# A change to a kernel

A Trainium2 kernel in Tile for eight cores. Each change is traced through the code before it is run; then its result is given, and at the end why.

## The inputs

From the reference program:

~~~python
kernel_name = 'mk_macaron_d1_jaxref_r8_251d3d'
~~~

The reference program's inputs, by name, type and shape, before any split over the cores:

~~~text
L0_attn_x: bfloat16 [4, 1024, 128]
L0_attn_w_attn: bfloat16 [384, 128]
L0_attn_b_attn: bfloat16 [384]
L0_attn_la_attn: bfloat16 [32, 128]
L0_attn_lb_attn: bfloat16 [384, 32]
L0_attn_w_proj: bfloat16 [128, 128]
L0_attn_b_proj: bfloat16 [128]
L0_attn_la_proj: bfloat16 [32, 128]
L0_attn_lb_proj: bfloat16 [128, 32]
L0_ffn_wg_red: bfloat16 [16, 128]
L0_ffn_wg: bfloat16 [8, 16]
L0_ffn_w1: bfloat16 [8, 128, 512]
L0_ffn_b1: bfloat16 [8, 512]
L0_ffn_w2: bfloat16 [8, 512, 128]
L0_ffn_b2: bfloat16 [8, 128]
~~~

## The kernel

This version passes the check below.

~~~python
import numpy as np
from concourse import mybir, bass
import concourse.replica_groups as rg
from concourse.libnrt import PhysicalAddress
BF = mybir.dt.bfloat16
F32 = mybir.dt.float32
I32 = mybir.dt.int32
AF = mybir.ActivationFunctionType
OP = mybir.AluOpType
AX = mybir.AxisListType
POOL = mybir.EngineType.Pool
PE = mybir.EngineType.PE
ACT = mybir.EngineType.Activation
NE = 8
SC = 1.0 / np.sqrt(8.0)
def input_shard_spec():
    return {"L0_attn_x": (("core_a", "core_b"), None, None)}
def _route(arm, rank):
    base = arm.logical - arm.logical % 8
    ph = rg.logical_to_physical_core_id(base + rank, arm.node_id_4)
    pa = PhysicalAddress.from_phys(ph, node_id=arm.node_id_4)
    return dict(pid=pa.pnc, routing_id=pa.rid, dma_engine_mask=rg.get_dma_mask_from_physical(int(arm) % 128, ph))
def kernel(tc, ins, outs):
    nc = tc.nc
    I = {k.replace("L0_", ""): v for k, v in ins.items()}
    with (
        tc.sbuf_pool(name="cst", bufs=1) as cst,
        tc.sbuf_pool(name="wk", bufs=2) as wk,
        tc.sbuf_pool(name="pp", bufs=10) as pp,
        tc.psum_pool(name="psS", bufs=2) as psS,
        tc.psum_pool(name="psY", bufs=2) as psY,
        tc.psum_pool(name="psM", bufs=2) as psM,
    ):
        def mf32(nm):
            return psM.tile([128, 512], F32, name=nm, tag="M")
        def mbf(nm):
            return psM.tile([128, 1024], BF, name=nm, tag="M")
        identf = cst.tile([128, 128], F32, name="identf")
        nc.gpsimd.memset(identf[:], 1.0)
        nc.gpsimd.affine_select(out=identf[:], in_=identf[:], pattern=[[1, 128]], base=0, channel_multiplier=-1, compare_op=OP.is_equal, fill=0.0)
        ident = cst.tile([128, 128], BF, name="ident")
        nc.gpsimd.tensor_copy(ident[:], identf[:])
        Tb = cst.tile([128, 128], BF, name="Tb")
        nc.gpsimd.affine_select(out=Tb[:], in_=identf[:], pattern=[[0, 128]], base=-127, channel_multiplier=1, compare_op=OP.not_equal, fill=-1.0)
        mhalf = cst.tile([128, 2], F32, name="mhalf")
        nc.vector.memset(mhalf[:], -0.5)
        zz = cst.tile([128, 512], BF, name="zz")
        nc.vector.memset(zz[:], 0.0)
        pid = nc.sync.partition_id()
        par = nc.sync.snap(pid % 2)
        xb = cst.tile([128, 4, 128], BF, name="xb")
        xv = I["attn_x"][0].rearrange("(t i two) c -> i t two c", two=2, i=128)
        w1s = cst.tile([128, NE, 512], BF, name="w1s")
        w1p = cst.tile([128, NE, 512], BF, name="w1p")
        w2s = cst.tile([128, NE, 4, 128], BF, name="w2s")
        wgr = cst.tile([16, 128], BF, name="wgr")
        wgs = cst.tile([NE, 16], BF, name="wgs")
        b2s = cst.tile([NE, 128], BF, name="b2s")
        def ldw1(eng, e):
            eng.dma_start(out=w1s[:, e:e + 2], in_=I["ffn_w1"][e:e + 2].rearrange("e c h -> c e h"))
        nc.sync.dma_start(out=xb[:, 0:2], in_=xv[:, 0:2, bass.ds(par, 1), :])
        ldw1(nc.scalar, 0)
        nc.scalar.dma_start(out=wgs[:], in_=I["ffn_wg"][:, :])
        nc.scalar.dma_start(out=wgr[:], in_=I["ffn_wg_red"][:, :])
        nc.sync.dma_start(out=xb[:, 2:4], in_=xv[:, 2:4, bass.ds(par, 1), :])
        for e in range(2, NE, 2):
            ldw1(nc.sync, e)
        for e in range(0, NE, 2):
            nc.sync.dma_start(out=w2s[:, e:e + 2], in_=I["ffn_w2"][e:e + 2].rearrange("e (p j) c -> p e (j c)", p=128).rearrange("p e (j c) -> p e j c", c=128))
        misc = np.zeros((128, 4 + 32 + 2), np.float32)
        for j in range(4):
            misc[:, j] = (np.arange(128) // 8) % 4 == j
        misc[:, 4:36] = np.tile(np.arange(8, 0, -1), 4)[None, :]
        misc[:, 36:38] = 1.0
        misc[1, 36] = 0.0
        misc_d = nc.inline_tensor(misc, "c_misc")
        misc = cst.tile([128, 36], F32, name="misc")
        wat = cst.tile([128, 3, 128], BF, name="wat")
        lbt = cst.tile([128, 3, 32], BF, name="lbt")
        la = cst.tile([32, 128], BF, name="la")
        wpt = cst.tile([128, 128], BF, name="wpt")
        lbp = cst.tile([128, 32], BF, name="lbp")
        lap = cst.tile([32, 128], BF, name="lap")
        bat = cst.tile([1, 384], BF, name="bat")
        bpr = cst.tile([1, 128], BF, name="bpr")
        v0 = cst.tile([128, 1], F32, name="v0")
        nc.gpsimd.dma_start(out=w1p[127:128], in_=I["ffn_b1"][:, :].unsqueeze(0))
        nc.gpsimd.dma_start(out=misc[:], in_=misc_d[:, 0:36])
        nc.gpsimd.dma_start(out=b2s[:], in_=I["ffn_b2"][:, :])
        nc.gpsimd.dma_start(out=la[:], in_=I["attn_la_attn"][:, :])
        nc.gpsimd.dma_start(out=bat[:], in_=I["attn_b_attn"][:].unsqueeze(0))
        nc.gpsimd.dma_start(out=lap[:], in_=I["attn_la_proj"][:, :])
        nc.gpsimd.dma_start(out=bpr[:], in_=I["attn_b_proj"][:].unsqueeze(0))
        nc.sync.dma_start(out=wat[:], in_=I["attn_w_attn"].rearrange("(a p) c -> p a c", p=128))
        nc.sync.dma_start(out=lbt[:], in_=I["attn_lb_attn"].rearrange("(a p) c -> p a c", p=128))
        nc.sync.dma_start(out=wpt[:], in_=I["attn_w_proj"][:, :])
        nc.sync.dma_start(out=lbp[:], in_=I["attn_lb_proj"][:, :])
        nc.sync.dma_start(out=v0[:], in_=misc_d[:, 36:38][:, bass.ds(par, 1)])
        onesb = cst.tile([1, 128], BF, name="onesb")
        nc.vector.memset(onesb[:], 1.0)
        xnf = []
        for a in range(4):
            t_ = cst.tile([128, 2, 128], BF, name=f"xnf{a}")
            nc.vector.memset(t_[:, :, 127:128], 1.0)
            xnf.append(t_)
        rev = misc[:, 4:36].rearrange("p (t e) -> p t e", t=4)
        vs = cst.tile([128, 8, 16, 9], BF, name="vs")
        nc.vector.memset(vs[:], 1.0)
        xpeer = cst.tile([128, 520], BF, name="xpeer")
        nc.vector.memset(xpeer[:], 0)
        gath = cst.tile([128, 4, 4, 2, 128], BF, name="gath")
        nc.vector.memset(gath[:], 0)
        nc.scalar.preload_act_table(AF.Gelu)
        pz = psM.tile([128, 512], F32, name="pz", tag="M")
        for _ in range(9):
            nc.tensor.matmul(pz[:], lhsT=zz[:, 0:128], rhs=zz[:], start=True, stop=True, skip_group_check=True)
        def warm(n):
            for _ in range(n):
                nc.tensor.matmul(pz[:], lhsT=zz[:, 0:128], rhs=zz[:], start=True, stop=True, skip_group_check=True)
        def w1prep(e):
            pu = psS.tile([128, 2, 512], F32, name="puw", tag="S")
            for k in range(2):
                nc.tensor.matmul(pu[:, k], lhsT=Tb[:], rhs=w1s[:, e + k], start=True, stop=True, skip_group_check=True)
            nc.scalar.activation(w1p[0:127, e:e + 2], pu[0:127], AF.Copy)
        wc = cst.tile([128, 8], F32, name="wc")
        def gate_w():
            wsq = cst.tile([NE, 16], F32, name="wsq")
            nc.vector.tensor_mul(wsq[:], wgs[:], wgs[:])
            wss = cst.tile([NE, 1], F32, name="wss")
            nc.vector.tensor_reduce(out=wss[:], in_=wsq[:], axis=AX.X, op=OP.add)
            nc.vector.tensor_scalar_max(wss[:], wss[:], 1e-8)
            nc.gpsimd.tensor_tensor(out=wss[:], in0=wss[:], in1=mhalf[0:NE, 0:1], op=OP.pow)
            wrs = wss[:]
            wrm = cst.tile([16, 1], F32, name="wrm")
            nc.vector.tensor_reduce(out=wrm[:], in_=wgr[:], axis=AX.X, op=OP.add)
            nc.vector.tensor_scalar_mul(wrm[:], wrm[:], 1.0 / 128)
            wgrf = cst.tile([16, 128], F32, name="wgrf")
            nc.vector.tensor_scalar(out=wgrf[:], in0=wgr[:], scalar1=wrm[:], scalar2=None, op0=OP.subtract)
            wgf = cst.tile([NE, 16], F32, name="wgf")
            nc.vector.tensor_scalar_mul(wgf[:], wgs[:], wrs)
            yield
            psw = mf32("psw")
            nc.tensor.transpose(psw[0:16, 0:8], wgf[:], identf[0:8, 0:8])
            wgT = cst.tile([16, 8], F32, name="wgT")
            nc.vector.tensor_copy(wgT[:], psw[0:16, 0:8])
            yield
            nc.tensor.matmul(psw[:, 8:16], lhsT=wgrf[:], rhs=wgT[:], start=True, stop=True)
            nc.vector.tensor_copy(wc[:], psw[:, 8:16])
        def ln(xf, h, nm, dst, ncol, res, gap=0):
            st = wk.tile([128, 2, 6], F32, name="st" + nm)
            mv = wk.tile([128, 2, 2], F32, name="mv" + nm)
            for k in range(2):
                nc.vector.bn_stats(out=st[:, k], in_=xf[:, 2 * h + k])
                nc.vector.bn_aggr(out=mv[:, k], in_=st[:, k])
            yt = wk.tile([128, 2], F32, name="rs" + nm)
            nc.gpsimd.tensor_scalar(out=yt[:], in0=mv[:, :, 1], scalar1=1e-5, scalar2=None, op0=OP.add)
            nc.gpsimd.tensor_tensor(out=yt[:], in0=yt[:], in1=mhalf[:], op=OP.pow)
            y = yt[:]
            for k in range(2):
                nc.vector.tensor_scalar(out=dst[:, k, 0:ncol], in0=xf[:, 2 * h + k, 0:ncol], scalar1=mv[:, k, 0:1], scalar2=y[:, k:k + 1], op0=OP.subtract, op1=OP.mult)
            res["rs"] = y
            for _ in range(gap):
                yield
            ptr = mbf("ptr")
            for k in range(2):
                nc.tensor.transpose(ptr[:, 128 * k:128 * k + 128], dst[:, k], ident[:])
            xnT = wk.tile([128, 256], BF, name="xnT" + nm)
            nc.vector.tensor_copy(xnT[:], ptr[:, 0:256])
            res["xnT"] = xnT
        def gating(xf, ts, nm, bf, rss, ress):
            n = len(ts)
            xTs = []
            for a in range(0, n, 2):
                pt = mbf("ptx") if bf else mf32("ptx")
                for k in range(2):
                    nc.tensor.transpose(pt[:, 128 * k:128 * k + 128], xf[:, ts[a + k]], (ident if bf else identf)[:])
                xT = wk.tile([128, 256], F32, name=f"xT{a}" + nm)
                nc.vector.tensor_copy(xT[:], pt[:, 0:256])
                xTs.append(xT)
            yield
            plg = mf32("plg")
            for a in range(n):
                nc.tensor.matmul(plg[:, 8 * a:8 * a + 8], lhsT=xTs[a // 2][:, 128 * (a % 2):128 * (a % 2) + 128], rhs=wc[:], start=True, stop=True, skip_group_check=True)
            pl = plg[:, 0:8 * n].rearrange("p (t e) -> p t e", t=n)
            bc = [128, n, NE]
            mx = wk.tile([128, n], F32, name="mx" + nm)
            nc.vector.tensor_reduce(out=mx[:], in_=pl, axis=AX.X, op=OP.max)
            d = wk.tile(bc, F32, name="d" + nm)
            nc.vector.tensor_sub(d[:], pl, mx[:].unsqueeze(2).to_broadcast(bc))
            eq = wk.tile(bc, F32, name="eq" + nm)
            nc.vector.scalar_tensor_tensor(out=eq[:], in0=d[:], scalar=0.0, in1=rev[:, 0:n], op0=OP.is_equal, op1=OP.mult)
            ds = wk.tile(bc, F32, name="ds" + nm)
            for a, rs in enumerate(r_["rs"] for r_ in rss):
                nc.vector.tensor_mul(ds[:, 2 * a:2 * a + 2], d[:, 2 * a:2 * a + 2], rs.unsqueeze(2).to_broadcast([128, 2, NE]))
            m2 = wk.tile([128, n], F32, name="m2" + nm)
            nc.vector.tensor_reduce(out=m2[:], in_=eq[:], axis=AX.X, op=OP.max)
            oh = wk.tile(bc, BF, name="oh" + nm)
            nc.vector.tensor_tensor(out=oh[:], in0=eq[:], in1=m2[:].unsqueeze(2).to_broadcast(bc), op=OP.is_equal)
            yield
            yield
            th = wk.tile(bc, F32, name="th" + nm)
            nc.scalar.activation(th[:], ds[:], AF.Tanh, scale=0.5)
            pot = mbf("pot")
            for a in range(n):
                nc.tensor.transpose(pot[0:8, 128 * a:128 * a + 128], oh[:, a], ident[:])
            ohT = wk.tile([8, 128 * n], BF, name="ohT" + nm)
            nc.vector.tensor_copy(ohT[:], pot[0:8, 0:128 * n])
            nc.vector.tensor_scalar(out=th[:], in0=th[:], scalar1=-1.0, scalar2=1.0, op0=OP.mult, op1=OP.add)
            nc.vector.reciprocal(th[:], th[:])
            sm = wk.tile([128, n], F32, name="sm" + nm)
            nc.vector.tensor_reduce(out=sm[:], in_=th[:], axis=AX.X, op=OP.add)
            nc.vector.tensor_scalar(out=sm[:], in0=sm[:], scalar1=4.0, scalar2=-16.0, op0=OP.mult, op1=OP.add)
            nc.vector.reciprocal(sm[:], sm[:])
            fac = wk.tile(bc, F32, name="fac" + nm)
            nc.vector.tensor_mul(fac[:], oh[:], sm[:].unsqueeze(2).to_broadcast(bc))
            yield
            pb = mf32("pb")
            acc = wk.tile([128, n, 128], F32, name="acc" + nm)
            for a in range(n):
                nc.tensor.matmul(pb[:, 128 * a:128 * a + 128], lhsT=ohT[:, 128 * a:128 * a + 128], rhs=b2s[:], start=True, stop=True, skip_group_check=True)
            for a in range(n):
                nc.vector.scalar_tensor_tensor(out=acc[:, a], in0=pb[:, 128 * a:128 * a + 128], scalar=sm[:, a:a + 1], in1=xf[:, ts[a]], op0=OP.mult, op1=OP.add)
            for a, res in enumerate(ress):
                res["acc"] = acc[:, 2 * a:2 * a + 2]
                res["fac"] = fac[:, 2 * a:2 * a + 2]
        def ffn_main(res, xo_of, hook):
            hhs = {}
            def up(e):
                pu = psS.tile([128, 2, 512], F32, name="pu", tag="S")
                for jj in range(4):
                    nc.tensor.matmul(pu[:, jj // 2, 256 * (jj % 2):256 * (jj % 2) + 256], lhsT=w1p[:, e].rearrange("c (p j) -> c j p", j=4)[:, jj], rhs=res["xnT"][:], start=True, stop=True, skip_group_check=True)
                hh = wk.tile([128, 4, 256], BF, name="hh", tag="hh", bufs=4)
                nc.scalar.activation(hh[:], pu[:].rearrange("p a (b c) -> p (a b) c", b=2), AF.Gelu)
                hhs[e] = hh
            up(0)
            pend = []
            for e in range(NE):
                if e + 1 < NE:
                    up(e + 1)
                hh = hhs[e]
                po = psY.tile([128, 2, 128], F32, name="po", tag="Y")
                for k in range(2):
                    for jj in range(4):
                        nc.tensor.matmul(po[:, k], lhsT=hh[:, jj, 128 * k:128 * k + 128], rhs=w2s[:, e, jj], start=(jj == 0), stop=(jj == 3), skip_group_check=True)
                    pend.append((e, k, po))
                hook(e)
                if "fac" in res:
                    for e_, k, po_ in pend:
                        fac, acc = res["fac"], res["acc"]
                        nc.vector.scalar_tensor_tensor(out=acc[:, k] if e_ < NE - 1 else xo_of(k), in0=po_[:, k], scalar=fac[:, k, e_:e_ + 1], in1=acc[:, k], op0=OP.mult, op1=OP.add)
                    pend = []
        def fold(wsrc, n, lbsrc, lasrc, dst):
            ptr = mbf("ptrw")
            for a in range(n):
                nc.tensor.transpose(ptr[0:32, 128 * a:128 * a + 128], lbsrc[:, a], ident[:])
            lbT = wk.tile([32, 384], BF, name="lbT")
            nc.scalar.activation(lbT[:, 0:128 * n], ptr[0:32, 0:128 * n], AF.Copy, scale=0.5)
            yield
            pf = mf32("pf")
            for a in range(n):
                nc.tensor.matmul(pf[:, 128 * a:128 * a + 128], lhsT=wsrc[:, a], rhs=ident[:], start=True, stop=False, skip_group_check=True)
                nc.tensor.matmul(pf[:, 128 * a:128 * a + 128], lhsT=lasrc[:], rhs=lbT[:, 128 * a:128 * a + 128], start=False, stop=True, skip_group_check=True)
            nc.scalar.activation(dst, pf[:, 0:128 * n], AF.Copy)
        AT = cst.tile([128, 384], BF, name="AT")
        PT = cst.tile([128, 128], BF, name="PT")
        bqc = cst.tile([128, 2], F32, name="bqc")
        bbc = cst.tile([128, 128], F32, name="bbc")
        def attn_prep():
            yield from fold(wat, 3, lbt, la, AT[:])
            yield
            yield from fold(wpt[:].unsqueeze(1), 1, lbp[:].unsqueeze(1), lap, PT[:])
            yield
            pbq = mf32("pbq")
            for a, s in enumerate((0, 256)):
                nc.tensor.matmul(pbq[:, a:a + 1], lhsT=bat[:, s:s + 128], rhs=onesb[:, 0:1], start=True, stop=True, skip_group_check=True)
            nc.vector.tensor_copy(bqc[:], pbq[:, 0:2])
            bvc = cst.tile([128, 1], BF, name="bvc")
            nc.vector.tensor_copy(bvc[:], bqc[:, 1:2])
            yield
            nc.tensor.matmul(pbq[0:1, 128:256], lhsT=bvc[:], rhs=PT[:], start=True, stop=True, skip_group_check=True)
            pbv = cst.tile([1, 128], BF, name="pbv")
            nc.vector.tensor_copy(pbv[:], pbq[0:1, 128:256])
            yield
            nc.tensor.matmul(pbq[:, 256:384], lhsT=onesb[:], rhs=bpr[:], start=True, stop=False, skip_group_check=True)
            nc.tensor.matmul(pbq[:, 256:384], lhsT=onesb[:], rhs=pbv[:], start=False, stop=True, skip_group_check=True)
            nc.vector.tensor_copy(bbc[:], pbq[:, 256:384])
        x1 = cst.tile([128, 4, 128], F32, name="x1")
        x1b = cst.tile([128, 4, 128], F32, name="x1b")
        x2 = cst.tile([128, 4, 128], F32, name="x2")
        xall = cst.tile([128, 8, 64, 2], BF, name="xall")
        qm = [cst.tile([128, 4, 256], BF, name=f"qm{h}") for h in range(2)]
        kT = [cst.tile([128, 4, 128], BF, name=f"kT{h}") for h in range(2)]
        def run(g):
            for _ in g:
                pass
        class Q:
            def __init__(self, *g):
                self.g = list(g)
            def step(self, n=1):
                for _ in range(n):
                    while self.g:
                        try:
                            next(self.g[0])
                            break
                        except StopIteration:
                            self.g.pop(0)
            def drain(self):
                while self.g:
                    self.step()
        def wait(n):
            for _ in range(n):
                yield
        with tc.collective(replica_groups=[list(range(8))], shared_outs=[xpeer[:], gath[:]], sems=4) as cc:
            def lnb(h, gap):
                xn = wk.tile([128, 2, 128], BF, name="xnb")
                res = {}
                yield from ln(x1, h, "b", xn, 128, res, gap)
                xnT = res["xnT"]
                for arm in tc.SwitchCoreId([POOL], n=128):
                    sh = arm.logical % 2
                    cc.remote_dma(xpeer[:, 256 * h + sh:256 * h + sh + 256], xnT[:], remote_sem=cc.sems[h], **_route(arm, (arm.logical % 8) ^ 1))
                cc.wait_inc(cc.sems[h], 16, acquire=[xpeer[:, 256 * h:256 * h + 257]])
                nc.vector.tensor_copy(xall[:, 4 * h:4 * h + 4, :, 0], xnT[:].rearrange("p (m i) -> p m i", m=4))
                yield
                pq = mf32("pq")
                nc.tensor.matmul(pq[:, 0:256], lhsT=AT[:, 0:128], rhs=xnT[:], start=True, stop=True)
                qf = wk.tile([128, 256], BF, name="qf")
                nc.vector.tensor_scalar_add(qf[:], pq[:, 0:256], bqc[:, 0:1])
                for jj in range(4):
                    nc.vector.tensor_scalar_mul(qm[h][:, jj], qf[:], misc[:, jj:jj + 1])
                nc.gpsimd.tensor_add(x1b[:, 2 * h:2 * h + 2], x1[:, 2 * h:2 * h + 2], bbc[:].unsqueeze(1).to_broadcast([128, 2, 128]))
                yield
            def kv(h):
                nc.vector.tensor_copy(xall[:, 4 * h:4 * h + 4, :, 1], xpeer[:, 256 * h:256 * h + 256].rearrange("p (m i) -> p m i", m=4))
                pk = mf32("pk")
                nc.tensor.matmul(pk[:], lhsT=AT[:, 128:256], rhs=xall[:, 4 * h:4 * h + 4].rearrange("p m i s -> p (m i s)"), start=True, stop=True)
                if h == 0:
                    nc.scalar.activation(kT[h][:].rearrange("p m i -> p (m i)"), pk[:], AF.Copy)
                else:
                    nc.vector.tensor_copy(kT[h][:].rearrange("p m i -> p (m i)"), pk[:])
                pv_ = mf32("pv")
                for k in range(4):
                    nc.tensor.matmul(pv_[:, 128 * k:128 * k + 128], lhsT=xall[:, 4 * h + k].rearrange("p i s -> p (i s)"), rhs=AT[:, 256:384], start=True, stop=True, skip_group_check=True)
                nc.vector.tensor_copy(vs[:, 4 * h:4 * h + 4, :, 0:8], pv_[:].rearrange("p (m h d) -> p m h d", m=4, h=16))
                if h == 0:
                    nc.vector.tensor_scalar_mul(vs[:, 0], vs[:, 0], v0[:])
                yield
            def attn(h, hook):
                ya = psY.tile([128, 2, 16, 9], F32, name="ya", tag="Y")
                b0 = 4 * h
                def piece(S, b, off, r, jj, m):
                    q0 = max(0, 64 * (m - b0))
                    n = 256 - q0
                    nc.tensor.matmul(S[:, b, off:off + n], lhsT=kT[m // 4][32 * r:32 * r + 32, m % 4], rhs=qm[h][32 * r:32 * r + 32, jj, q0:256], start=True, stop=True, skip_group_check=True)
                    return off + n
                def causal(ap, n):
                    nc.gpsimd.affine_select(out=ap, in_=ap, pattern=[[0, n], [2, 64]], base=1, channel_multiplier=-1, compare_op=OP.is_ge, fill=0.0)
                loc = {}
                def shared(rp):
                    S = psS.tile([128, 2, 512], F32, name="S", tag="S")
                    P = pp.tile([128, 2, 512], BF, name="Psh", tag="Psh", bufs=2)
                    for jj in range(4):
                        for b, r in enumerate(rp):
                            piece(S, b, 128 * jj, r, jj, b0 + 2)
                            loc[(r, jj, b0 + 2)] = (P, b, 128 * jj)
                    nc.scalar.activation(P[:], S[:], AF.Exp, scale=SC)
                    causal(P[:].rearrange("p b (j i) -> p (b j) i", j=4)[:, :, 0:64], 8)
                def tile_(rp, jj, ms):
                    S = psS.tile([128, 2, 512], F32, name="S", tag="S")
                    P = pp.tile([128, 2, 512], BF, name="P", tag="P")
                    offs = [0, 0]
                    for m in ms:
                        for b, r in enumerate(rp):
                            loc[(r, jj, m)] = (P, b, offs[b])
                            offs[b] = piece(S, b, offs[b], r, jj, m)
                    nc.scalar.activation(P[:], S[:], AF.Exp, scale=SC)
                    if ms[0] == b0:
                        for off in (0, 256, 448):
                            causal(P[:, :, off:off + 64], 2)
                def pvs(keys):
                    full, part = [], []
                    for r, jj, m in keys:
                        Pt, b, off = loc[(r, jj, m)]
                        hd = 4 * r + jj
                        for u in range(2):
                            q0 = 128 * u - max(0, 64 * (m - b0))
                            if q0 >= 0:
                                full.append((ya[:, u, hd], Pt[:, b, off + q0:off + q0 + 128], vs[:, m, hd]))
                            elif q0 == -64:
                                part.append((ya[64:128, u, hd], Pt[:, b, off:off + 64], vs[:, m, hd]))
                    for dst, lhsT, rhs in full + part:
                        nc.tensor.matmul(dst, lhsT=lhsT, rhs=rhs, start=False, stop=True, skip_group_check=True)
                nc.tensor.matmul(ya[:].rearrange("p u h d -> p (u h d)"), lhsT=zz[:, 0:128], rhs=zz[:, 0:288], start=True, stop=True, skip_group_check=True)
                steps = []
                for rp in ((0, 1), (2, 3)):
                    steps.append((lambda rp=rp: shared(rp), [(r, jj, b0 + 2) for jj in range(4) for r in rp]))
                    for jj in range(4):
                        for ms in ([[0, 1], [2, 3]] if h else []) + [[b0, b0 + 1, b0 + 3]]:
                            steps.append((lambda rp=rp, jj=jj, ms=ms: tile_(rp, jj, ms), [(r, jj, m) for m in ms for r in rp]))
                LAG = 2
                for n_, (f, _) in enumerate(steps):
                    f()
                    if n_ >= LAG:
                        pvs(steps[n_ - LAG][1])
                    hook(n_)
                for n_ in range(len(steps) - LAG, len(steps)):
                    pvs(steps[n_][1])
                return ya
            def proj(h, ya):
                rec = wk.tile([128, 2, 16], F32, name="rec")
                nc.vector.reciprocal(rec[:], ya[:, :, :, 8])
                yb = wk.tile([128, 2, 128], BF, name="yb")
                nc.vector.tensor_mul(yb[:].rearrange("p u (h d) -> p (u h) d", h=16), ya[:, :, :, 0:8].rearrange("p u h d -> p (u h) d"), rec[:].rearrange("p u h -> p (u h)").unsqueeze(2).to_broadcast([128, 32, 8]))
                yield
                pyt = mbf("pyt")
                for u in range(2):
                    nc.tensor.transpose(pyt[:, 128 * u:128 * u + 128], yb[:, u], ident[:])
                yT = wk.tile([128, 256], BF, name="yT")
                nc.vector.tensor_copy(yT[:], pyt[:, 0:256])
                yield
                pw = mf32("pw")
                for u in range(2):
                    nc.tensor.matmul(pw[:, 128 * u:128 * u + 128], lhsT=yT[:, 128 * u:128 * u + 128], rhs=PT[:], start=True, stop=True, skip_group_check=True)
                nc.vector.tensor_add(x2[:, 2 * h:2 * h + 2].rearrange("p t c -> p (t c)"), pw[:, 0:256], x1b[:, 2 * h:2 * h + 2].rearrange("p t c -> p (t c)"))
            def send(h):
                for arm in tc.SwitchCoreId([POOL], n=128):
                    r = arm.logical % 8
                    if r != 0:
                        for t in (2 * h, 2 * h + 1):
                            cc.remote_dma(gath[:, r // 2, t, r % 2], gath[:, 0, t, 0], remote_sem=cc.sems[2 + h], **_route(arm, 0))
                    else:
                        tot = 0
                        for k in range(1, 8):
                            s = rg.logical_to_physical_core_id(arm.logical + k, arm.node_id_4)
                            tot += 2 * bin(rg.get_dma_mask_from_physical(s, int(arm) % 128)).count("1")
                        cc.wait_inc(cc.sems[2 + h], tot, acquire=[gath[:, :, 2 * h:2 * h + 2]])
                for b in range(4):
                    o = outs[0][b].rearrange("(t i two) c -> i t (two c)", two=2, i=128)[:, 2 * h:2 * h + 2]
                    (nc.sync, nc.scalar)[b % 2].dma_start(out=o, in_=gath[:, b, 2 * h:2 * h + 2].rearrange("p t s c -> p t (s c)"))
            R = [{} for _ in range(4)]
            def gating_l(h):
                yield from gating(x2, [2 * h, 2 * h + 1], f"c{h}", False, [R[2 + h]], [R[2 + h]])
            def main():
                q = Q(lnb(1, 4), kv(1))
                ya0 = attn(0, lambda n: q.step() if n >= 1 else None)
                q.drain()
                q = Q(proj(0, ya0), ln(x2, 0, "c0", xnf[2], 127, R[2], 3), wait(1), gating_l(0))
                ya1 = attn(1, lambda n: q.step() if n >= 2 else None)
                q.drain()
                q = Q(proj(1, ya1), ln(x2, 1, "c1", xnf[3], 127, R[3], 2), gating_l(1))
                ffn_main(R[2], lambda k: gath[:, 0, k, 0], lambda e: q.step())
                q.drain()
                send(0)
                ffn_main(R[3], lambda k: gath[:, 0, 2 + k, 0], lambda e: None)
                send(1)
            with tc.manual_schedule(engines={PE, ACT}):
                lna = ln(xb, 0, "a0", xnf[0], 127, R[0], 1)
                next(lna)
                gw = gate_w()
                next(gw)
                warm(8)
                w1prep(0)
                warm(2)
                w1prep(2)
                run(lna)
            with tc.manual_schedule(engines={ACT}):
                q = Q(gw, ln(xb, 1, "a1", xnf[1], 127, R[1]), gating(xb, [0, 1, 2, 3], "a", True, [R[0], R[1]], [R[0], R[1]]), attn_prep())
                def hook_a(e):
                    q.step(2 if e == 0 else 1)
                    if e in (0, 1):
                        w1prep(4 + 2 * e)
                ffn_main(R[0], lambda k: x1[:, k], hook_a)
                q.drain()
                q = Q(lnb(0, 1), wait(2), kv(0))
                ffn_main(R[1], lambda k: x1[:, 2 + k], lambda e: q.step(1) if e > 1 else None)
                q.drain()
                main()
~~~

## The check

Each version is built for the chip and then run in the instruction-level simulator with its race detector on. The run must end, and the outputs must be finite and agree with the reference within bounds. A version can fail by a data race, a semaphore race, a deadlock, NaN or inf, wrong values, a read of memory that it has not written, or a refusal by the build. The simulator fills memory that was never written with NaN and refuses most reads of bytes that still belong to an earlier tile. Tile gives a tile its slot at its first write; tiles of one tag take their slots in the order in which the code first writes them, while other ready work may be reordered; a deadlock over slots is found when the kernel is built.

## Change 1, to the kernel above

~~~diff
--- before.py
+++ after.py
@@ -1,3 +1,4 @@
+from contextlib import nullcontext
 import numpy as np
 from concourse import mybir, bass
 import concourse.replica_groups as rg
@@ -35,46 +36,19 @@
             return psM.tile([128, 512], F32, name=nm, tag="M")
         def mbf(nm):
             return psM.tile([128, 1024], BF, name=nm, tag="M")
+        MAN = {PE, ACT, POOL, mybir.EngineType.DVE, mybir.EngineType.SP}
         identf = cst.tile([128, 128], F32, name="identf")
-        nc.gpsimd.memset(identf[:], 1.0)
-        nc.gpsimd.affine_select(out=identf[:], in_=identf[:], pattern=[[1, 128]], base=0, channel_multiplier=-1, compare_op=OP.is_equal, fill=0.0)
         ident = cst.tile([128, 128], BF, name="ident")
-        nc.gpsimd.tensor_copy(ident[:], identf[:])
         Tb = cst.tile([128, 128], BF, name="Tb")
-        nc.gpsimd.affine_select(out=Tb[:], in_=identf[:], pattern=[[0, 128]], base=-127, channel_multiplier=1, compare_op=OP.not_equal, fill=-1.0)
         mhalf = cst.tile([128, 2], F32, name="mhalf")
-        nc.vector.memset(mhalf[:], -0.5)
         zz = cst.tile([128, 512], BF, name="zz")
-        nc.vector.memset(zz[:], 0.0)
-        pid = nc.sync.partition_id()
-        par = nc.sync.snap(pid % 2)
         xb = cst.tile([128, 4, 128], BF, name="xb")
-        xv = I["attn_x"][0].rearrange("(t i two) c -> i t two c", two=2, i=128)
         w1s = cst.tile([128, NE, 512], BF, name="w1s")
         w1p = cst.tile([128, NE, 512], BF, name="w1p")
         w2s = cst.tile([128, NE, 4, 128], BF, name="w2s")
         wgr = cst.tile([16, 128], BF, name="wgr")
         wgs = cst.tile([NE, 16], BF, name="wgs")
         b2s = cst.tile([NE, 128], BF, name="b2s")
-        def ldw1(eng, e):
-            eng.dma_start(out=w1s[:, e:e + 2], in_=I["ffn_w1"][e:e + 2].rearrange("e c h -> c e h"))
-        nc.sync.dma_start(out=xb[:, 0:2], in_=xv[:, 0:2, bass.ds(par, 1), :])
-        ldw1(nc.scalar, 0)
-        nc.scalar.dma_start(out=wgs[:], in_=I["ffn_wg"][:, :])
-        nc.scalar.dma_start(out=wgr[:], in_=I["ffn_wg_red"][:, :])
-        nc.sync.dma_start(out=xb[:, 2:4], in_=xv[:, 2:4, bass.ds(par, 1), :])
-        for e in range(2, NE, 2):
-            ldw1(nc.sync, e)
-        for e in range(0, NE, 2):
-            nc.sync.dma_start(out=w2s[:, e:e + 2], in_=I["ffn_w2"][e:e + 2].rearrange("e (p j) c -> p e (j c)", p=128).rearrange("p e (j c) -> p e j c", c=128))
-        misc = np.zeros((128, 4 + 32 + 2), np.float32)
-        for j in range(4):
-            misc[:, j] = (np.arange(128) // 8) % 4 == j
-        misc[:, 4:36] = np.tile(np.arange(8, 0, -1), 4)[None, :]
-        misc[:, 36:38] = 1.0
-        misc[1, 36] = 0.0
-        misc_d = nc.inline_tensor(misc, "c_misc")
-        misc = cst.tile([128, 36], F32, name="misc")
         wat = cst.tile([128, 3, 128], BF, name="wat")
         lbt = cst.tile([128, 3, 32], BF, name="lbt")
         la = cst.tile([32, 128], BF, name="la")
@@ -84,39 +58,59 @@
         bat = cst.tile([1, 384], BF, name="bat")
         bpr = cst.tile([1, 128], BF, name="bpr")
         v0 = cst.tile([128, 1], F32, name="v0")
-        nc.gpsimd.dma_start(out=w1p[127:128], in_=I["ffn_b1"][:, :].unsqueeze(0))
-        nc.gpsimd.dma_start(out=misc[:], in_=misc_d[:, 0:36])
-        nc.gpsimd.dma_start(out=b2s[:], in_=I["ffn_b2"][:, :])
-        nc.gpsimd.dma_start(out=la[:], in_=I["attn_la_attn"][:, :])
-        nc.gpsimd.dma_start(out=bat[:], in_=I["attn_b_attn"][:].unsqueeze(0))
-        nc.gpsimd.dma_start(out=lap[:], in_=I["attn_la_proj"][:, :])
-        nc.gpsimd.dma_start(out=bpr[:], in_=I["attn_b_proj"][:].unsqueeze(0))
-        nc.sync.dma_start(out=wat[:], in_=I["attn_w_attn"].rearrange("(a p) c -> p a c", p=128))
-        nc.sync.dma_start(out=lbt[:], in_=I["attn_lb_attn"].rearrange("(a p) c -> p a c", p=128))
-        nc.sync.dma_start(out=wpt[:], in_=I["attn_w_proj"][:, :])
-        nc.sync.dma_start(out=lbp[:], in_=I["attn_lb_proj"][:, :])
-        nc.sync.dma_start(out=v0[:], in_=misc_d[:, 36:38][:, bass.ds(par, 1)])
         onesb = cst.tile([1, 128], BF, name="onesb")
-        nc.vector.memset(onesb[:], 1.0)
-        xnf = []
-        for a in range(4):
-            t_ = cst.tile([128, 2, 128], BF, name=f"xnf{a}")
-            nc.vector.memset(t_[:, :, 127:128], 1.0)
-            xnf.append(t_)
+        vs = cst.tile([128, 8, 16, 9], BF, name="vs")
+        xpeer = cst.tile([128, 520], BF, name="xpeer")
+        gath = cst.tile([128, 4, 4, 2, 128], BF, name="gath")
+        xnf = [cst.tile([128, 2, 128], BF, name=f"xnf{a}") for a in range(4)]
+        misc = np.zeros((128, 4 + 32 + 2), np.float32)
+        for j in range(4):
+            misc[:, j] = (np.arange(128) // 8) % 4 == j
+        misc[:, 4:36] = np.tile(np.arange(8, 0, -1), 4)[None, :]
+        misc[:, 36:38] = 1.0
+        misc[1, 36] = 0.0
+        misc_d = nc.inline_tensor(misc, "c_misc")
+        misc = cst.tile([128, 36], F32, name="misc")
         rev = misc[:, 4:36].rearrange("p (t e) -> p t e", t=4)
-        vs = cst.tile([128, 8, 16, 9], BF, name="vs")
-        nc.vector.memset(vs[:], 1.0)
-        xpeer = cst.tile([128, 520], BF, name="xpeer")
-        nc.vector.memset(xpeer[:], 0)
-        gath = cst.tile([128, 4, 4, 2, 128], BF, name="gath")
-        nc.vector.memset(gath[:], 0)
-        nc.scalar.preload_act_table(AF.Gelu)
         pz = psM.tile([128, 512], F32, name="pz", tag="M")
-        for _ in range(9):
-            nc.tensor.matmul(pz[:], lhsT=zz[:, 0:128], rhs=zz[:], start=True, stop=True, skip_group_check=True)
         def warm(n):
             for _ in range(n):
                 nc.tensor.matmul(pz[:], lhsT=zz[:, 0:128], rhs=zz[:], start=True, stop=True, skip_group_check=True)
+        def ldw1(eng, e):
+            eng.dma_start(out=w1s[:, e:e + 2], in_=I["ffn_w1"][e:e + 2].rearrange("e c h -> c e h"))
+        def setup():
+            pid = nc.sync.partition_id()
+            par = nc.sync.snap(pid % 2)
+            xv = I["attn_x"][0].rearrange("(t i two) c -> i t two c", two=2, i=128)
+            nc.sync.dma_start(out=xb[:, 0:2], in_=xv[:, 0:2, bass.ds(par, 1), :])
+            ldw1(nc.scalar, 0)
+            nc.scalar.dma_start(out=wgs[:], in_=I["ffn_wg"][:, :])
+            nc.scalar.dma_start(out=wgr[:], in_=I["ffn_wg_red"][:, :])
+            nc.scalar.dma_start(out=misc[:], in_=misc_d[:, 0:36])
+            nc.sync.dma_start(out=xb[:, 2:4], in_=xv[:, 2:4, bass.ds(par, 1), :])
+            for e in range(2, NE, 2):
+                ldw1(nc.sync, e)
+            for e in range(0, NE, 2):
+                nc.sync.dma_start(out=w2s[:, e:e + 2], in_=I["ffn_w2"][e:e + 2].rearrange("e (p j) c -> p e (j c)", p=128).rearrange("p e (j c) -> p e j c", c=128))
+            nc.sync.dma_start(out=wat[:], in_=I["attn_w_attn"].rearrange("(a p) c -> p a c", p=128))
+            nc.sync.dma_start(out=lbt[:], in_=I["attn_lb_attn"].rearrange("(a p) c -> p a c", p=128))
+            nc.sync.dma_start(out=wpt[:], in_=I["attn_w_proj"][:, :])
+            nc.sync.dma_start(out=lbp[:], in_=I["attn_lb_proj"][:, :])
+            nc.sync.dma_start(out=v0[:], in_=misc_d[:, 36:38][:, bass.ds(par, 1)])
+            nc.gpsimd.memset(identf[:], 1.0)
+            nc.gpsimd.affine_select(out=identf[:], in_=identf[:], pattern=[[1, 128]], base=0, channel_multiplier=-1, compare_op=OP.is_equal, fill=0.0)
+            nc.gpsimd.affine_select(out=Tb[:], in_=identf[:], pattern=[[0, 128]], base=-127, channel_multiplier=1, compare_op=OP.not_equal, fill=-1.0)
+            nc.gpsimd.tensor_copy(ident[:], identf[:])
+            nc.gpsimd.dma_start(out=w1p[127:128], in_=I["ffn_b1"][:, :].unsqueeze(0))
+            nc.gpsimd.dma_start(out=b2s[:], in_=I["ffn_b2"][:, :])
+            nc.vector.memset(zz[:], 0.0)
+            nc.vector.memset(mhalf[:], -0.5)
+            nc.vector.memset(onesb[:], 1.0)
+            for a in range(4):
+                nc.vector.memset(xnf[a][:, :, 127:128], 1.0)
+            nc.vector.memset(xpeer[:], 0)
+            nc.vector.memset(gath[:], 0)
+            nc.scalar.preload_act_table(AF.Gelu)
         def w1prep(e):
             pu = psS.tile([128, 2, 512], F32, name="puw", tag="S")
             for k in range(2):
@@ -294,13 +288,15 @@
             for _ in g:
                 pass
         class Q:
-            def __init__(self, *g):
+            def __init__(self, *g, urgent=True):
                 self.g = list(g)
+                self.u = urgent
             def step(self, n=1):
                 for _ in range(n):
                     while self.g:
                         try:
-                            next(self.g[0])
+                            with tc.high_priority() if self.u else nullcontext():
+                                next(self.g[0])
                             break
                         except StopIteration:
                             self.g.pop(0)
@@ -453,18 +449,26 @@
                 send(0)
                 ffn_main(R[3], lambda k: gath[:, 0, 2 + k, 0], lambda e: None)
                 send(1)
-            with tc.manual_schedule(engines={PE, ACT}):
+            with tc.manual_schedule(engines=MAN):
+                setup()
                 lna = ln(xb, 0, "a0", xnf[0], 127, R[0], 1)
                 next(lna)
                 gw = gate_w()
                 next(gw)
-                warm(8)
+                lnb1 = ln(xb, 1, "a1", xnf[1], 127, R[1], 1)
+                warm(9)
                 w1prep(0)
-                warm(2)
+                warm(3)
                 w1prep(2)
                 run(lna)
+                next(lnb1)
+                nc.vector.memset(vs[:], 1.0)
+                nc.gpsimd.dma_start(out=la[:], in_=I["attn_la_attn"][:, :])
+                nc.gpsimd.dma_start(out=bat[:], in_=I["attn_b_attn"][:].unsqueeze(0))
+                nc.gpsimd.dma_start(out=lap[:], in_=I["attn_la_proj"][:, :])
+                nc.gpsimd.dma_start(out=bpr[:], in_=I["attn_b_proj"][:].unsqueeze(0))
             with tc.manual_schedule(engines={ACT}):
-                q = Q(gw, ln(xb, 1, "a1", xnf[1], 127, R[1]), gating(xb, [0, 1, 2, 3], "a", True, [R[0], R[1]], [R[0], R[1]]), attn_prep())
+                q = Q(gw, lnb1, gating(xb, [0, 1, 2, 3], "a", True, [R[0], R[1]], [R[0], R[1]]), attn_prep())
                 def hook_a(e):
                     q.step(2 if e == 0 else 1)
                     if e in (0, 1):
~~~

### Trace

1. The diff, hunk by hunk.
 - Import: `nullcontext` is added.
 - Top of kernel: `MAN` names five engines. The constants, loads and memsets leave the place before `with tc.collective(...)`; only `cst.tile` calls stay there, and the first nine `pz` matmuls are dropped.
 - `setup()` holds the moved work: SP, ACT and Pool DMAs, the `identf`, `ident` and `Tb` construction, and memsets of `zz`, `mhalf`, `onesb`, `xnf`, `xpeer` and `gath`. `misc` now loads through the ACT queue.
 - `Q.step` wraps `next` in `tc.high_priority()`.
 - The first manual block covers `MAN`, calls `setup()`, creates `lnb1` with gap 1, and warms 9 and 3 times. After `run(lna)` come `next(lnb1)`, the `vs` memset, and four Pool DMAs.
 - The second block's `Q` takes `lnb1` in place of a fresh `ln` with gap 0.

2. Names. Does `setup` see the numpy `misc` or the tile? `misc_d` is formed from the array, then `misc` is rebound to the tile, and `setup()` runs much later. Its closure therefore finds the tile, and `misc_d[:, 0:36]` fits `[128, 36]` F32. `rev` is only a view of that tile, first read in `gating`, after the DMA. `par`, `pid` and `xv` are local and used only inside `setup`. No unbound name appears.

3. First writer of each moved buffer.
 - `zz`: memset in `setup`, then `warm(9)`.
 - `Tb`: affine_select, then `w1prep(0)`.
 - `identf`: memset, an in-place select, then the two readers in `setup`, `Tb` and `ident`.
 - `w1p[127:128]`: Pool DMA; `w1prep` writes rows 0 to 126.
 - `la`, `bat`, `lap`, `bpr`: loaded at the end of the first block; `attn_prep` reads them in the second.
 - `vs`: memset to 1.0 before `kv` overwrites columns 0:8, leaving column 8 for the sums.
 Every read has an earlier writer in code, so Tile draws the dependency.

4. Do five in-order streams close a cycle in the manual block?
 - DVE: memsets, `bn_stats` and `bn_aggr` of a0, two `tensor_scalar`, the `gate_w` ops, the `xnT` copy, the a1 statistics, two `tensor_scalar` of a1, `vs`.
 - Pool: identity work, two DMAs, a0 add and pow, the `wss` pow, a1 add and pow, four DMAs.
 - DVE's a0 `tensor_scalar` needs Pool's a0 pow, which needs DVE's earlier `mv`. DVE's `wgf` multiply needs Pool's `wss` pow, which needs DVE's earlier clamp.
 - PE: 9 warms (`zz`), prep 0 (`Tb`, `w1s`), 3 warms, prep 2, two transposes. ACT issues its DMAs, then the two copies.
 Every edge points backwards in code order, so no cycle forms.

5. PSUM slots. Tag "M" has 2: `pz` takes one at the first warm, and a0's `ptr` takes the other. `pz` ends with `warm(3)`, its last use, since `warm` is called nowhere later. `psw` takes that slot afterwards, and a1's `ptr` takes the one a0's `xnT` copy frees. Tag "S" gives prep 0 and prep 2 one slot each, freed by ACT copies. The slots circulate.

6. Does gap 1 shift the queue? Formerly, at hook e=0 the two steps did: `gw` to its second yield; then the end of `gw`, all of `ln` a1, and `gating` to its first yield. Now `next(lnb1)` has stopped at the gap yield after setting `res["rs"]`. The second step finishes `gw`, then resumes `lnb1`, which runs its transposes to the end, pops, and enters `gating` to its first yield. The step count is the same, and R[1]["xnT"] exists before the second `ffn_main`. No value changes.

7. High priority. Each `next` enters and leaves the context within one step, so the context does not span a yield. It changes scheduling preference, while first writes of one tag keep code order and data edges remain. The printed lines show nothing it breaks.

8. The shared buffers. `tc.collective(... shared_outs=[xpeer[:], gath[:]], sems=4)` names the memory that peers write. In the old code `nc.vector.memset(xpeer[:], 0)` and `nc.vector.memset(gath[:], 0)` stood before that line, so opening the collective could depend on them. Now both are issued inside it, on DVE, after the open. What holds a peer's `cc.remote_dma(xpeer[...])` behind this core's memset?

9. Candidates for that order.
 - `cc.wait_inc(cc.sems[h], 16, ...)` orders the receiver's later reads after arrival; it says nothing about the receiver's earlier memset.
 - The sender's own program: its `remote_dma` follows its own `xnT` and its own memset, on another core.
 - The collective's ready signals, for which peers wait. Those belong to the collective's opening as far as the printed text shows, and the open now precedes the memset. Dependency tracking would then put the memset after the open, not before the signal.
 So core 1's write of `xpeer[:, 1:257]`-type ranges on core 0 has no printed edge from core 0's memset of all 520 columns. The cores are independent streams; the Trainium skill's overview says engines are ordered only through semaphores.

10. The same for `gath`. On core 0, peers write `gath[:, r // 2, t, r % 2]`, for example r=7: `gath[:, 3, t, 1]`. Core 0's memset covers those bytes. The first exchange, through `sems[0]` and `sems[1]`, pairs rank r only with r^1. Core 7's send to core 0 therefore has no chain through pair messages: 7 hears only from 6, and 0 only from 1. Time separates the two accesses widely, but time is not an order to a race detector. Local writes to `gath[:, 0, k, 0]` inside the collective are disjoint from what peers write on core 0, so they do not show that a full memset inside is safe.

11. Could the ready signal be emitted late, at the first remote use, and thus include the memset? The lines that place it are not printed. Values would in practice survive, since the memset runs in the first microseconds, so wrong numbers are unlikely.

12. Weighing. Names, slots, engine orders and queue steps close. The open place is the pair of memsets moved past the collective's opening: a write to shared memory with no visible order against a peer's remote write. If the signal is sent at opening, this is a race on every schedule. The forecast is a data race on `xpeer` or `gath`, with a pass remaining possible if the signal trails the memsets.

Verdict before the run: it fails with a data race (chance of passing: 40 in 100).

### Result

The version failed with a data race.

~~~text
concourse.bass_interp.WorkerRaceCondition: Worker process crashed during simulation: 2 (exit code 1), 3 (exit code 1), 5 (exit code 1), 8 (exit code 1)
Worker 2 raised bass_rust.RaceCondition: Multi-core race on xpeer_135: prior op issued by core 1, current op issued by core 0 (detected on core 1)
WRITE(xpeer_135) without proper synchronization with prior op WRITE(xpeer_135) which is core 1 DVE instruction #8, but this WRITE is only synchronized with core 1 DVE instructions through #0.
Prior Instruction I-196 : DVE Memset wait:S[DMAHOSTGEN0_88]>=16 out=[dt.uint32@xpeer_135_set:[[260, 128], [1, 260]]] mode=Const constant=0  layer=timed_kernel
Current Instruction I-618 :  PL RemoteDMAHostgenTriggerAnt wait:S[monotonic_255]>=R[Pool_monotonic_255_cnt] out=[dt.bfloat16@xpeer_135_set:[[520, 128], [1, 256]]] in=[dt.bfloat16@xnTb_611_set:[[256, 128], [1, 256]]] local_sem_update=SyncUpdate(sync_type='semaphore', id=126, ant_name='DMAHOSTGEN1_88', update_mode='sem-add-imm', update_value=16, update_reg=None) dma_engine_masks=[65535] alu_ops=[0] n_srcs=[1] n_dsts=[1] dst_core_ids=[5] dst_routing_ids=[0] dst_write_sems=[101] dst_write_sem_names=['collective_0_88'] src_core_ids=[256] src_read_sems=[256] src_read_sem_names=['']  layer=timed_kern [cut]
Prior Instruction Traceback:
File "kernel.py", line 453, in kernel
setup()
File "kernel.py", line 111, in setup
nc.vector.memset(xpeer[:], 0)
Current Instruction Traceback:
File "kernel.py", line 479, in kernel
ffn_main(R[1], lambda k: x1[:, 2 + k], lambda e: q.step(1) if e > 1 else None)
File "kernel.py", line 240, in ffn_main
hook(e)
File "kernel.py", line 479, in <lambda>
~~~

## Trying a fix

Steps 8 and 9 hold: core 0's `RemoteDMAHostgenTriggerAnt` meets core 1's `xpeer` memset, DVE #8, ordered only through #0. Step 10 names the same slip in `gath`. Both memsets must precede the collective's opening, as before the change.

~~~diff
--- before.py
+++ after.py
@@ -63,4 +63,6 @@
         xpeer = cst.tile([128, 520], BF, name="xpeer")
         gath = cst.tile([128, 4, 4, 2, 128], BF, name="gath")
+        nc.vector.memset(xpeer[:], 0)
+        nc.vector.memset(gath[:], 0)
         xnf = [cst.tile([128, 2, 128], BF, name=f"xnf{a}") for a in range(4)]
         misc = np.zeros((128, 4 + 32 + 2), np.float32)
@@ -109,6 +111,4 @@
             for a in range(4):
                 nc.vector.memset(xnf[a][:, :, 127:128], 1.0)
-            nc.vector.memset(xpeer[:], 0)
-            nc.vector.memset(gath[:], 0)
             nc.scalar.preload_act_table(AF.Gelu)
         def w1prep(e):
~~~

Both shared buffers are again written before `tc.collective(...)` opens, the place from which the passing kernel ordered peers' writes after them. No slot, tile or count changes, and the rest of `setup()` stays in the manual block. The remaining risk is a second fault that the early race hid, in the wider manual schedule or the high-priority steps; the build has already accepted both, so a pass is likely. Chance of passing: 88 in 100.

The patched version passed the check.

The pass confirms that the two memsets before the opening clear the `xpeer` race and that the check finds no second fault behind it. It does not prove the `gath` half alone, which no run tested, and the patched version was not run on a chip. The patch cures the fault. It gives up the fixed place of these two memsets in the `MAN` block; the rest of `setup()` stays there.

## Why change 1 failed

The rule, that a local initialising write to bytes a peer will write must precede the opening or be ordered before that peer's write in some other way, comes from the code and the message, not from a skill page. Before the change both memsets stood ahead of the `with tc.collective(...)` line, so the opening came after them and peers' writes after the opening.

The sender runs a whole `ffn_main(R[0], ...)` first, so the memset is likely long done when the peer's data lands (not run). No chip run is shown, but nothing enforces that order: a memset that came after the peer's data would replace it with zeros.

The trace in hindsight. The forecast before the first run was right, for the right cause. Steps 8 and 9 decided it.

Step 6 holds: the old second step ran to `gating`'s first yield, and so does the new one; only the a1 statistics, the add and pow on them and the two scaling writes are issued earlier. Step 1 is not exact in "only `cst.tile` calls stay there": `pz = psM.tile(...)` and `misc_d = nc.inline_tensor(misc, "c_misc")` also stay before the collective, and nothing turns on it.

Step 11's open doubt, a ready signal late enough to include the memset, is settled for `xpeer` by the race. It rested on lines left out. `gath` in step 10 is likely the same; the printed message does not name it.

To carry over. When a change moves initialising writes, check whether any buffer listed in `shared_outs` is now written locally after its `tc.collective` opens, on bytes that a peer writes and with nothing that orders the local write before the peer's, since a later `wait_inc` does not order that write against a peer's `remote_dma`.
